# A change to a kernel

A Trainium2 kernel in raw Bass. Each change is traced through the code before it is run; then its result is given, and at the end why.

## The inputs

From the reference program:

~~~python
kernel_name = 'mk_cond_seq_d1_seqx_r4_e9ce3f'
~~~

The reference program's inputs, by name, type and shape:

~~~text
x: float32 [2, 1024, 288]
cond_1152: float32 [2, 288]
L0_cond_w_adaln: float32 [288, 1728]
L0_cond_b_adaln: float32 [1728]
L0_cond_w_qkv: float32 [288, 864]
L0_cond_b_qkv: float32 [864]
L0_cond_w_proj: float32 [288, 288]
L0_cond_b_proj: float32 [288]
L0_cond_w_gate: float32 [288, 4]
L0_cond_w1: float32 [4, 288, 1152]
L0_cond_b1: float32 [4, 1152]
L0_cond_w2: float32 [4, 1152, 288]
L0_cond_b2: float32 [4, 288]
~~~

## The kernel

This version passes the check below. Parts that the changes do not touch are left out, as marked.

~~~python
from contextlib import ExitStack
import concourse.bass as bass
from concourse import mybir
ALU = mybir.AluOpType
ACT = mybir.ActivationFunctionType
AX = mybir.AxisListType
F32 = mybir.dt.float32
F32R = mybir.dt.float32r
P = 128
B, N, C = 2, 1024, 288
T = B * N
NT = T // P
NH, HD = 16, 18
HP = 32
HA = HD + 1
GH = 4
NG = NH // GH
GG = B * NG
GC = GH * HD
HALF = N // 2
KT = N // P
QT = HALF // P
MOD = 6 * C
NE, H = 4, 1152
HT = H // P
CH = 512
NCH = T // CH
TCH = CH // P
EXPERT_WORDS = (3 + 2) * H + 2 * HT * C
REM = C - 2 * P
LN_EPS = 1e-6
SCALE = HD ** -0.5
SH_MSA, SC_MSA = 0, C
G_MSA, SH_MLP, SC_MLP, G_MLP = 0, C, 2 * C, 3 * C
PRODUCTS = [(0, 0, 0, 0), (0, 1, 0, 1), (0, 2, 0, 2), (0, 0, 1, 0), (0, 1, 1, 1), (1, 0, 0, 0), (1, 1, 0, 1)]
def f32(ap):
    return ap.bitcast(F32)
def split_weights(eng, hi, lo, raw, done):
    n = done[1]
    eng.tensor_copy(hi, raw).then_inc(done[0], 1)
    eng.wait_ge(done[0], n + 1)
    eng.tensor_tensor(lo, raw[:, 0:2], f32(hi[:, 0:2]), ALU.subtract).then_inc(done[0], 1)
    for i, q in enumerate((1, 3)):
        s = slice(q * HP, q * HP + REM)
        eng.wait_ge(done[0], n + 2 + i)
        eng.tensor_tensor(hi[s, 2], raw[s, 2], f32(hi[s, 2]), ALU.subtract).then_inc(done[0], 1)
    eng.wait_ge(done[0], n + 4)
def load_rows(eng, dst, w, sem):
    eng.dma_start(dst[:, 0:2], w[0:2 * P].rearrange("(k p) n -> p k n", p=P)).then_inc(sem, 16)
    for q in range(4):
# ... lines 51 to 57 stand in the diff
        if extra:
            extra(r)
def build_kernel(nc, x, cond, w_adaln, b_adaln, w_qkv, b_qkv, w_proj, b_proj, w_gate, w1, b1, w2, b2, out):
    outer = ExitStack()
    def sb(stack, name, shape, dt=F32):
        return stack.enter_context(nc.sbuf_tensor(name, shape, dt))
    def pb(stack, name, shape, dt=F32):
        return stack.enter_context(nc.psum_tensor(name, shape, dt))
    def sem(stack, name):
        return stack.enter_context(nc.semaphore(name))
    o_dram = nc.dram_tensor("o_scratch", (B, 2, P, QT, C), F32, kind="Internal").ap()
    xt = x.rearrange("b (t p) c -> p (b t) c", p=P)
    ot = out.rearrange("b (t p) c -> p (b t) c", p=P)
    outer.enter_context(nc.allow_non_contiguous_dma(reason="biases and the condition are laid out by column"))
    with outer:
        stretch = sb(outer, "stretch", [P, max(5 * T, EXPERT_WORDS)], F32R)
        x_hi = stretch[:, 0:3 * T].rearrange("p (k t) -> p k t", k=3)
        x_lo = stretch[:, 3 * T:5 * T].rearrange("p (k t) -> p k t", k=2)
        late = LateWeights(nc, sb, sem, outer, w_proj, b_proj, w_gate, w1, b1, w2, stretch)
        mod_late = sb(outer, "mod_late", [P, B, 4 * C])
        ident = sb(outer, "ident", [P, P])
        half_neg = sb(outer, "half_neg", [P, NT])
        setup_and_attention = ExitStack()
        with setup_and_attention:
            v_aug = sb(setup_and_attention, "v_aug", [P, NT, NH, HA])
            wqk = (sb(setup_and_attention, "wqk_raw", [P, 3, 2, GC]),
                   sb(setup_and_attention, "wqk_hi", [P, 3, 2, GH, HP], F32R),
                   sb(setup_and_attention, "wqk_lo", [P, 2, 2, GH, HP], F32R),
                   sb(setup_and_attention, "bqk", [P, GG, 2]),
                   sem(setup_and_attention, "w_ld"), sem(setup_and_attention, "w_split"),
                   sem(setup_and_attention, "bias_ld"))
            parts = sb(setup_and_attention, "parts", [P, 4, 2, HALF], F32R)
            late.stage_in(parts)
            setup(nc, sb, pb, sem, xt, cond, w_adaln, b_adaln, w_qkv, b_qkv, x_hi, x_lo, mod_late, ident, half_neg, v_aug,
                  wqk)
            attention(nc, sb, pb, sem, w_qkv, x_hi, x_lo, ident, v_aug, wqk, parts, o_dram, late)
        experts(nc, sb, pb, sem, xt, ot, o_dram, b2, mod_late, ident, half_neg, late)
def split_tiles(flat, hi_tiles, lo_tiles, n, at):
    mid, end = at + hi_tiles * n, at + (hi_tiles + lo_tiles) * n
    return (flat[:, at:mid].rearrange("p (k n) -> p k n", k=hi_tiles),
            flat[:, mid:end].rearrange("p (k n) -> p k n", k=lo_tiles))
class LateWeights:
    PIECE = 3 * P
    PIECES = 6
    def __init__(self, nc, sb, sem, outer, w_proj, b_proj, w_gate, w1, b1, w2, stretch):
        self.nc, self.w_proj, self.b_proj, self.w_gate, self.w1, self.b1, self.w2 = \
            nc, w_proj, b_proj, w_gate, w1, b1, w2
        self.wp_hi = sb(outer, "wp_hi", [P, 3, C], F32R)
        self.wp_lo = sb(outer, "wp_lo", [P, 2, C], F32R)
        self.wg_hi = sb(outer, "wg_hi", [P, 3, NE], F32R)
        self.wg_lo = sb(outer, "wg_lo", [P, 2, NE], F32R)
        self.bp_raw = sb(outer, "bp_raw", [2 * HP, C])
        self.bp = sb(outer, "bp", [2 * HP, C], F32R)
        self.ones = sb(outer, "ones", [2 * HP, P], F32R)
        self.b1c = sb(outer, "b1c", [P, NE, HT])
        self.b1_ld = sem(outer, "b1_ld")
        self.bp_zero = sem(outer, "bp_zero")
        self.bp_ld = sem(outer, "bp_ld")
        self.bp_ok = sem(outer, "bp_ok")
        self.wp_ld = sem(outer, "wp_ld")
        self.wg_ld = sem(outer, "wg_ld")
        self.wp_ok = sem(outer, "wp_ok")
        self.wg_ok = sem(outer, "wg_ok")
        self.piece_ld = [sem(outer, f"piece_ld{i}") for i in range(2)]
        self.piece_hi = sem(outer, "piece_hi")
        self.piece_step = sem(outer, "piece_step")
        self.piece_ok = sem(outer, "piece_ok")
        self.places = []
        self.add_place(stretch)
    def add_place(self, flat):
        self.places.append((split_tiles(flat, 3, 2, H, 0), split_tiles(flat, HT, HT, C, 5 * H)))
    def stage_in(self, parts):
        words = f32(parts[:].rearrange("p a b n -> p (a b n)"))
        n = 3 * self.PIECE
        self.raw0 = [words[:, i * n:(i + 1) * n].rearrange("p (k n) -> p k n", k=3) for i in range(2)]
        self.wp_raw = words[:, 2 * n:2 * n + 3 * C].rearrange("p (k n) -> p k n", k=3)
        self.wg_raw = words[:, 2 * n + 3 * C:2 * n + 3 * (C + NE)].rearrange("p (k n) -> p k n", k=3)
    def raw(self, e, i):
        return self.raw0[i % 2] if e == 0 else self.w_raw[:, i % 2]
    def load_biases(self, eng):
# ... lines 138 to 209 left out
def split_group_weights(eng, wqk, g):
    wqk_raw, wqk_hi, wqk_lo, _, w_ld, w_split, _ = wqk
# ... lines 212 to 223 left out
def setup(nc, sb, pb, sem, xt, cond, w_adaln, b_adaln, w_qkv, b_qkv, x_hi, x_lo, mod_late, ident, half_neg, v_aug,
          wqk):
    ctx = ExitStack()
    KC, KN = 96, 3
    wqk_raw, wqk_hi, wqk_lo, bqk, w_ld, _, bias_ld = wqk
    with ctx:
        mod_early = sb(ctx, "mod_early", [P, B, 2 * C])
        x_in = sb(ctx, "x_in", [P, NT, C])
# ... lines 232 to 240 left out
        stats = sb(ctx, "stats", [P, NT, 6])
        mv = sb(ctx, "mv", [P, NT, 2])
        veps = sb(ctx, "veps", [P, NT])
        rstd = sb(ctx, "rstd", [P, NT])
        shift = sb(ctx, "shift", [P, NT])
# ... lines 246 to 251 left out
        x_ld = [sem(ctx, f"x_ld{i}") for i in range(NT // 4)]
# ... lines 253 to 265 left out
        stat_ok = sem(ctx, "stat_ok")
# ... lines 267 to 283 left out
        def _(sp):
            for b in range(B):
                sp.dma_start(cond_t[:, :, b], cond[b].rearrange("(k p) -> p k", p=KC)).then_inc(cond_ld, 16)
            for part, cols in enumerate((slice(0, EARLY), slice(EARLY, MOD))):
# ... lines 288 to 291 left out
                if part == 0:
                    for i in range(0, NT, 4):
                        sp.dma_start(x_in[:, i:i + 4], xt[:, i:i + 4]).then_inc(x_ld[i // 4], 16)
# ... lines 295 to 303 left out
        def _(pool):
# ... lines 305 to 319 left out
            def add_shift(t):
# ... lines 321 to 323 left out
                nc.gpsimd.tensor_tensor(h[:, t % 4, 0:C], xm[:, t % 2], mod_early[:, t // KT, SH_MSA:SH_MSA + C],
                                        ALU.add).then_inc(h_ok, 1)
            rounds((2, add_shift))
# ... lines 327 to 329 left out
        def _(act):
# ... lines 331 to 335 left out
            def normalise(t):
# ... lines 337 to 339 left out
                nc.scalar.activation(xn[:, t % 2], x_in[:, t], ACT.Identity, scale=rstd[:, t:t + 1],
# ... lines 341 to 348 left out
            rounds((5, high_part), (3, remainder), (0, normalise))
        @block.vector
        def _(dve):
# ... lines 352 to 354 left out
            nc.vector.tensor_scalar(sig[:], sig[:], 1.0, None, ALU.add).then_inc(silu_step, 1)
# ... lines 356 to 363 left out
            def moments(b):
                for t in range(b * KT, (b + 1) * KT):
                    dve.wait_ge(x_ld[t // 4], 16)
                    nc.vector.bn_stats(stats[:, t], x_in[:, t]).then_inc(stat_ok, 1)
                for t in range(b * KT, (b + 1) * KT):
                    dve.wait_ge(stat_ok, t + 1)
                    nc.vector.bn_aggr(mv[:, t], stats[:, t]).then_inc(mv_ok, 1)
                s = slice(b * KT, (b + 1) * KT)
                dve.wait_ge(mv_ok, (b + 1) * KT)
                nc.vector.tensor_scalar(veps[:, s], mv[:, s, 1], LN_EPS, None, ALU.add).then_inc(veps_ok, 1)
            def shifts(b):
                s = slice(b * KT, (b + 1) * KT)
                dve.wait_ge(rstd_ok, b + 1)
                nc.vector.tensor_tensor(shift[:, s], mv[:, s, 0], rstd[:, s], ALU.mult).then_inc(shift_ok, 1)
                dve.wait_ge(shift_ok, 2 * b + 1)
                nc.vector.tensor_scalar(shift[:, s], shift[:, s], -1.0, None, ALU.mult).then_inc(shift_ok, 1)
            def modulation(i):
# ... lines 381 to 383 left out
                nc.vector.tensor_scalar(dst, mod_ps[i % 3][:, 0:C], 1.0 if j in (1, 4) else 0.0, None, ALU.add)\
# ... lines 385 to 405 left out
            def values(t):
                dve.wait_ge(v_mm, t + 1)
                nc.vector.tensor_tensor(v_aug[:, t, :, 0:HD], v_ps[t % 2][:, 0:C].rearrange("p (h d) -> p h d", d=HD),
                                        bv[:].rearrange("p (h d) -> p h d", d=HD), ALU.add).then_inc(v_ok, 1)
# ... lines 410 to 412 left out
            rounds((8, values), (6, low_parts), (1, scale), extra=late_modulation)
        @block.tensor
        def _(pe):
# ... lines 416 to 449 left out
            rounds((7, values), (4, transposes), extra=late_modulation)
# ... lines 451 to 455 left out
def plan(g):
    tiles, proj, rows, outs = ([[] for _ in range(STEPS)] for _ in range(4))
# ... lines 458 to 477 left out
def attention(nc, sb, pb, sem, w_qkv, x_hi, x_lo, ident, v_aug, wqk, parts, o_dram, late):
    ctx = ExitStack()
    with ctx:
# ... lines 481 to 529 left out
        def _(sp):
# ... lines 531 to 555 left out
            def store(g, half):
# ... lines 557 to 565 left out
            for g in range(GG):
# ... lines 567 to 570 left out
                else:
                    load_rows_of_max(g, 1)
                    store(g - 1, 1)
# ... lines 574 to 586 left out
                store(g, 0)
# ... lines 588 to 591 left out
            store(GG - 1, 1)
# ... lines 593 to 595 left out
        def _(pool):
# ... lines 597 to 616 left out
        def _(act):
# ... lines 618 to 663 left out
        def _(dve):
# ... lines 665 to 699 left out
            for g in range(GG):
                for tiles, _, row_turns, out_turns in zip(*plan(g)):
# ... lines 702 to 709 left out
        def _(pe):
# ... lines 711 to 752 left out
                half, kt, s = st // KT, st % KT, g % 2
                if kt == 0:
                    pe.wait_ge(rows_ld[half], 32 * (g + 1))
                for h in heads:
                    n = 64 * g + 4 * st + h
                    if not four_banks(g, st) or (st == WIDE and h < 2):
                        pe.wait_ge(exp_free, n + 1)
                    elif st == WIDE:
                        pe.wait_ge(max_free, 2 + 32 * GG)
                    else:
                        pe.wait_ge(exp_free, n - 1)
                    nc.tensor.matmul(score_bank(g, st, h), stack[s][:, h, 1, kt // QT, (kt % QT) * P:(kt % QT + 1) * P],
                                     stack[s][:, h, 0, half], start=True, stop=True).then_inc(score_mm, 1)
            def values(g, st):
                half, kt = st // KT, st % KT
                pe.wait_ge(exp_free, 2 + 64 * g + 4 * (st + 1))
                if kt == 0:
                    n = 2 * g + half
                    if isinstance(n, int) and n == 0:
                        pe.wait_ge(zero_ok, 1)
                    else:
                        pe.wait_ge(o_evac, n)
                tile = (g // NG) * KT + kt
                for h in range(GH):
                    mm = nc.tensor.matmul(o_ps[h * HP:h * HP + HA], v_aug[:, tile, (g % NG) * GH + h],
                                          probs[:, st % 2, h], start=(kt == 0), stop=(kt == KT - 1))
                mm.then_inc(pv_free, 1)
            for u in range(4):
                project(0, u)
            for m in range(MAXIMA):
                maximum(0, m)
                if m % 4 == 3:
                    project(1, m // 4)
            rows(0, 0)
            for m in range(MAXIMA, AHEAD):
                maximum(0, m)
            for g in range(GG):
                for st, (tiles, units, row_turns, out_turns) in enumerate(zip(*plan(g))):
                    if four_banks(g, st):
                        scores(g, st, range(GH))
                        values(g, st - 1)
                        for turn in out_turns:
                            outputs(*turn)
                        continue
                    scores(g, st, (0,))
                    for tile in tiles[:1]:
                        maximum(*tile)
                    scores(g, st, (1,))
                    if st >= 1:
                        values(g, st - 1)
                    elif g >= 1:
                        values(g - 1, STEPS - 1)
                    scores(g, st, (2,))
                    for tile in tiles[1:2]:
                        maximum(*tile)
                    scores(g, st, (3,))
                    for tile in tiles[2:]:
                        maximum(*tile)
                    for turn in row_turns:
                        rows(*turn)
                    for turn in out_turns:
                        outputs(*turn)
                    for unit in units:
                        project(*unit)
            values(GG - 1, STEPS - 1)
            outputs(GG - 1, 1)
def experts(nc, sb, pb, sem, xt, ot, o_dram, b2, mod_late, ident, half_neg, late):
    ctx = ExitStack()
    x1_dram = nc.dram_tensor("x1_scratch", (P, NT, C), F32, kind="Internal").ap()
    with ctx:
        late.w_raw = sb(ctx, "w_raw", [P, 2, 3, late.PIECE])
        x_hi = sb(ctx, "x2_hi", [P, 3, T], F32R)
        x_lo = sb(ctx, "x2_lo", [P, 2, T], F32R)
        b2b = sb(ctx, "b2b", [P, NE, C])
        gate_ps = pb(ctx, "gate_ps", [P, NT, NE])
        b2_ld = sem(ctx, "b2_ld")
        between(nc, sb, pb, sem, xt, o_dram, b2, x_hi, x_lo, mod_late, ident, half_neg, x1_dram, b2b,
                b2_ld, gate_ps, late)
        late.add_place(sb(ctx, "place1", [P, EXPERT_WORDS], F32R))
        mixture(nc, sb, pb, sem, ot, x_hi, x_lo, mod_late, x1_dram, b2b, b2_ld, gate_ps, late)
# ... lines 833 to 845 stand in the diff
        rstd = sb(ctx, "rstd2", [P, NT])
        xc = sb(ctx, "xc", [P, 3, C])
        xs = sb(ctx, "xs", [P, 3, C])
        h = sb(ctx, "h2", [P, 4, 3 * P])
        to_ps = [pb(ctx, f"to_ps{i}", [P, 3, P]) for i in range(3)]
# ... lines 851 to 858 stand in the diff
        olo_ok = sem(ctx, "olo_ok")
        y_mm = sem(ctx, "y_mm")
        gy_ok = sem(ctx, "gy_ok")
        x1_ok = sem(ctx, "x1_ok")
        stat_ok = sem(ctx, "stat_ok2")
        mv_ok = sem(ctx, "mv_ok2")
        veps_ok = sem(ctx, "veps_ok2")
        rstd_ok = sem(ctx, "rstd_ok2")
        xc_ok = sem(ctx, "xc_ok")
        xs_ok = sem(ctx, "xs_ok")
        h_ok = sem(ctx, "h_ok2")
        rem_ok = sem(ctx, "rem_ok2")
        tx_mm = sem(ctx, "tx_mm")
        hi_ok = sem(ctx, "hi_ok2")
        lo_ok = sem(ctx, "lo_ok2")
        gate_mm = sem(ctx, "gate_mm")
        block = ctx.enter_context(nc.Block())
        @block.sync
        def _(sp):
            def load(t):
                b, half, qt = t // KT, (t % KT) // QT, t % QT
                if t >= 4:
# ... lines 881 to 905 stand in the diff
                  .then_inc(rstd_ok, 1)
            def add_shift(t):
                pool.wait_ge(xs_ok, t + 1)
                if t >= 4:
                    pool.wait_ge(tx_mm, t - 3)
                nc.gpsimd.tensor_tensor(h[:, t % 4, 0:C], xs[:, t % 3], mod_late[:, t // KT, SH_MLP:SH_MLP + C],
                                        ALU.add).then_inc(h_ok, 1)
            rounds((12, add_shift), (10, root), (6, add_x))
        @block.scalar
        def _(act):
            def remainder(src, buf):
                rem = src[:, buf, 2 * P:C].unsqueeze(1).broadcast_to([P, 3, REM])
                return nc.scalar.copy(src[:, buf, C:3 * P].rearrange("p (q c) -> p q c", q=3), rem)
            def attn_remainder(t):
                act.wait_ge(o_ld[t % 4], 16 * (t // 4 + 1))
                remainder(o_in, t % 4).then_inc(orem_ok, 1)
            def attn_high(t):
                act.wait_ge(to_mm, t + 1)
                if t >= 3:
                    act.wait_ge(y_mm, t - 2)
                nc.scalar.copy(ot_hi[:, t % 3], to_ps[t % 3][:]).then_inc(ohi_ok, 1)
            def scale(t):
                act.wait_ge(xc_ok, t + 1)
                act.wait_ge(rstd_ok, t + 1)
                if t >= 3:
                    act.wait_ge(h_ok, t - 2)
                nc.scalar.activation(xs[:, t % 3], xc[:, t % 3], ACT.Copy, scale=rstd[:, t:t + 1]).then_inc(xs_ok, 1)
            def x_remainder(t):
                act.wait_ge(h_ok, t + 1)
                remainder(h, t % 4).then_inc(rem_ok, 1)
            def x_high(t):
                act.wait_ge(tx_mm, t + 1)
                nc.scalar.copy(x_hi[:, :, t * P:(t + 1) * P], tx_ps[t % 2][:]).then_inc(hi_ok, 1)
            rounds((15, x_high), (13, x_remainder), (11, scale), (2, attn_high), (0, attn_remainder))
        @block.vector
        def _(dve):
            def attn_low(t):
                dve.wait_ge(ohi_ok, t + 1)
                nc.vector.tensor_tensor(ot_lo[:, t % 3], to_ps[t % 3][:, 0:2], f32(ot_hi[:, t % 3, 0:2]), ALU.subtract)
                nc.vector.tensor_tensor(ot_hi[2 * HP:P, t % 3, 2], to_ps[t % 3][2 * HP:P, 2],
                                        f32(ot_hi[2 * HP:P, t % 3, 2]), ALU.subtract).then_inc(olo_ok, 1)
            def gate(t):
                dve.wait_ge(y_mm, t + 1)
                if t >= 2:
                    dve.wait_ge(x1_ok, t - 1)
                nc.vector.tensor_tensor(gy[:, t % 2], y_ps[t % 2][:, 0:C], mod_late[:, t // KT, G_MSA:G_MSA + C],
# ... lines 952 to 958 stand in the diff
            def variance_and_centre(t):
                dve.wait_ge(mv_ok, t + 1)
                if t >= 3:
# ... lines 962 to 968 stand in the diff
                s = slice(t * P, (t + 1) * P)
                dve.wait_ge(hi_ok, t + 1)
                nc.vector.tensor_tensor(x_lo[:, :, s], tx_ps[t % 2][:, 0:2], f32(x_hi[:, 0:2, s]), ALU.subtract)
                nc.vector.tensor_tensor(x_hi[2 * HP:P, 2, s], tx_ps[t % 2][2 * HP:P, 2], f32(x_hi[2 * HP:P, 2, s]),
                                        ALU.subtract).then_inc(lo_ok, 1)
            rounds((16, x_low), (9, variance_and_centre), (8, mean_and_variance), (7, moments),
                   (5, gate), (3, attn_low))
        @block.tensor
        def _(pe):
            def attn_transposes(t):
                pe.wait_ge(orem_ok, t + 1)
                if t >= 3:
                    pe.wait_ge(olo_ok, t - 2)
                for k in range(3):
                    mm = nc.tensor.transpose(to_ps[t % 3][:, k], o_in[:, t % 4, k * P:(k + 1) * P], ident[:])
                mm.then_inc(to_mm, 1)
            def project(t):
                pe.wait_ge(olo_ok, t + 1)
                if t == 0:
                    pe.wait_ge(late.wp_ok, 4)
                    pe.wait_ge(late.bp_ok, 4)
                if t >= 2:
                    pe.wait_ge(gy_ok, t - 1)
                nc.tensor.matmul(y_ps[t % 2][:, 0:C], late.ones[:], late.bp[:], start=True, stop=False)
                for i, (xs, xk, ws, wk) in enumerate(PRODUCTS):
                    mm = nc.tensor.matmul(y_ps[t % 2][:, 0:C], (ot_hi, ot_lo)[xs][:, t % 3, xk],
                                          (late.wp_hi, late.wp_lo)[ws][:, wk],
                                          start=False, stop=(i == 6))
                mm.then_inc(y_mm, 1)
            def x_transposes(t):
                pe.wait_ge(rem_ok, t + 1)
                if t >= 2:
                    pe.wait_ge(lo_ok, t - 1)
                for k in range(3):
                    mm = nc.tensor.transpose(tx_ps[t % 2][:, k], h[:, t % 4, k * P:(k + 1) * P], ident[:])
                mm.then_inc(tx_mm, 1)
            def gate(t):
                pe.wait_ge(lo_ok, t + 1)
                if t == 0:
                    pe.wait_ge(late.wg_ok, 4)
                for i, (xs, xk, ws, wk) in enumerate(PRODUCTS):
                    mm = nc.tensor.matmul(gate_ps[:, t], (x_hi, x_lo)[xs][:, xk, t * P:(t + 1) * P],
                                          (late.wg_hi, late.wg_lo)[ws][:, wk], start=(i == 0), stop=(i == 6))
                mm.then_inc(gate_mm, 1)
            rounds((17, gate), (14, x_transposes), (4, project), (1, attn_transposes))
def mixture(nc, sb, pb, sem, ot, x_hi, x_lo, mod_late, x1_dram, b2b, b2_ld, gate_ps, late):
    ctx = ExitStack()
    RING = 3
    LAG = 2
    assert HT % RING == 0
    with ctx:
        hid = sb(ctx, "hid", [P, RING, CH])
        hid_hi = sb(ctx, "hid_hi", [P, RING, CH], F32R)
        hid_lo = sb(ctx, "hid_lo", [P, RING, CH], F32R)
        acc = sb(ctx, "acc", [P, NT, C])
        part = sb(ctx, "part", [P, TCH, C])
        x1 = sb(ctx, "x1_in", [P, 2, C])
        gated = sb(ctx, "gated", [P, 2, C])
        res = sb(ctx, "res", [P, 2, C])
        logits = sb(ctx, "logits", [P, NT, NE])
        beats = sb(ctx, "beats", [P, NT, NE, NE])
        rank = sb(ctx, "rank", [P, NT, NE])
        top = sb(ctx, "top", [P, NT])
        shifted = sb(ctx, "shifted", [P, NT, NE])
        weight = sb(ctx, "weight", [P, NT, NE])
        kept = sb(ctx, "kept", [P, NT, NE])
        wsum = sb(ctx, "wsum", [P, NT])
        winv = sb(ctx, "winv", [P, NT])
        cw = sb(ctx, "cw", [P, NT, NE])
        h_ps = [pb(ctx, f"h_ps{i}", [P, CH]) for i in range(RING)]
        y_ps = [pb(ctx, f"e_ps{i}", [P, 512]) for i in range(TCH)]
        logits_ok = sem(ctx, "logits_ok")
        top_ok = sem(ctx, "top_ok")
        shifted_ok = sem(ctx, "shifted_ok")
        gexp_ok = sem(ctx, "gexp_ok")
        beats_ok = sem(ctx, "beats_ok")
        rank_ok = sem(ctx, "rank_ok")
        kept_ok = sem(ctx, "kept_ok")
        wsum_ok = sem(ctx, "wsum_ok")
        winv_ok = sem(ctx, "winv_ok")
# ... lines 1049 to 1070 left out
        def _(sp):
# ... lines 1072 to 1074 left out
            for t in range(NT):
                if t >= 2:
                    sp.wait_ge(res_ok, t - 1)
                sp.dma_start(x1[:, t % 2], x1_dram[:, t]).then_inc(x1_ld[t % 2], 16)
# ... lines 1079 to 1081 left out
            sp.wait_ge(res_ok, NT)
            sp.dma_start(ot[:, NT - 1], res[:, (NT - 1) % 2]).then_inc(out_st[(NT - 1) % 2], 16)
            for i in range(2):
                sp.wait_ge(out_st[i], 16 * NT // 2)
        @block.gpsimd
        def _(pool):
            pool.sem_inc(add_ok, TCH)
            for e in range(NE):
                for c in range(NCH):
# ... lines 1091 to 1095 left out
                    for t in range(TCH):
                        tile = TCH * c + t
                        n = NT * e + tile
                        pool.wait_ge(bias_ok, n + 1)
                        pool.wait_ge(part_ok, TCH + n + 1)
                        nc.gpsimd.tensor_tensor(acc[:, tile], acc[:, tile], part[:, t], ALU.add).then_inc(add_ok, 1)
        @block.scalar
        def _(act):
# ... lines 1104 to 1124 left out
        def _(dve):
# ... lines 1126 to 1132 left out
            for i in range(NE):
                for js, beat in ((slice(0, i), ALU.is_gt), (slice(i + 1, NE), ALU.is_ge)):
                    if js.stop > js.start:
                        nc.vector.tensor_tensor(beats[:, :, js, i],
                                                logits[:, :, i:i + 1].broadcast_to([P, NT, js.stop - js.start]),
# ... lines 1138 to 1140 left out
            nc.vector.tensor_tensor(shifted[:], logits[:], top[:].unsqueeze(2).broadcast_to([P, NT, NE]),
                                    ALU.subtract).then_inc(shifted_ok, 1)
            dve.wait_ge(beats_ok, compared)
            nc.vector.tensor_reduce(rank[:], beats[:], AX.X, ALU.add).then_inc(rank_ok, 1)
# ... lines 1145 to 1149 left out
            nc.vector.tensor_reduce(wsum[:], kept[:], AX.X, ALU.add).then_inc(wsum_ok, 1)
# ... lines 1151 to 1153 left out
            nc.vector.tensor_tensor(cw[:], kept[:], winv[:].unsqueeze(2).broadcast_to([P, NT, NE]),
# ... lines 1155 to 1157 left out
            def finish(tile):
                n = NT * (NE - 1) + tile
# ... lines 1160 to 1166 left out
                nc.vector.tensor_tensor(res[:, tile % 2], gated[:, tile % 2], x1[:, tile % 2], ALU.add)\
                  .then_inc(res_ok, 1)
            for e in range(NE):
                def chunk(c, n, e=e):
                    for ht in range(HT):
# ... lines 1172 to 1178 left out
                        if 3 <= ht < 3 + TCH:
# ... lines 1180 to 1183 left out
                            else:
                                dve.wait_ge(add_ok, TCH + n * TCH + t + 1 - NT)
                                nc.vector.scalar_tensor_tensor(out=acc_t, in0=b2b[:, e], scalar=cw_t, in1=acc_t,
                                                               op0=ALU.mult, op1=ALU.add).then_inc(bias_ok, 1)
# ... lines 1188 to 1190 left out
            for t in range(NT - TCH, NT):
                finish(t)
        @block.tensor
        def _(pe):
# ... lines 1195 to 1241 left out
~~~

## The check

Each version is built for the chip and then run in the instruction-level simulator with its race detector on. The run must end, and the outputs must be finite and agree with the reference within bounds. A version can fail by a data race, a semaphore race, a deadlock, NaN or inf, wrong values, a read of memory that it has not written, or a refusal by the build. The simulator fills memory that was never written with NaN and refuses most reads of bytes that still belong to an earlier tile.

## Change 1, to the kernel above

~~~diff
--- before.py
+++ after.py
@@ -51,7 +51,7 @@
         eng.dma_start(dst[q * HP:q * HP + REM, 2], w[2 * P:C]).then_inc(sem, 16)
 LOADS = 5
 def rounds(*stages, extra=None):
-    for r in range(NT + max(d for d, _ in stages)):
+    for r in range(min(d for d, _ in stages), NT + max(d for d, _ in stages)):
         for d, stage in stages:
             if 0 <= r - d < NT:
                 stage(r - d)
@@ -833,13 +833,14 @@
 def between(nc, sb, pb, sem, xt, o_dram, b2, x_hi, x_lo, mod_late, ident, half_neg, x1_dram, b2b,
             b2_ld, gate_ps, late):
     ctx = ExitStack()
+    DEEP = 6
     with ctx:
         o_in = sb(ctx, "o_in", [P, 4, 3 * P])
-        x_in = sb(ctx, "xr", [P, 4, C])
+        x_in = sb(ctx, "xr", [P, DEEP, C])
         ot_hi = sb(ctx, "ot_hi", [P, 3, 3, P], F32R)
         ot_lo = sb(ctx, "ot_lo", [P, 3, 2, P], F32R)
         gy = sb(ctx, "gy", [P, 2, C])
-        x1 = sb(ctx, "x1", [P, 4, C])
+        x1 = sb(ctx, "x1", [P, DEEP, C])
         stats = sb(ctx, "stats2", [P, 2, 6])
         mv = sb(ctx, "mv2", [P, 4, 2])
         veps = sb(ctx, "veps2", [P, NT])
@@ -851,8 +852,8 @@
         y_ps = [pb(ctx, f"y_ps{i}", [P, 512]) for i in range(2)]
         tx_ps = [pb(ctx, f"tx_ps{i}", [P, 3, P]) for i in range(2)]
         o_ld = [sem(ctx, f"o_ld{i}") for i in range(4)]
-        xr_ld = [sem(ctx, f"xr_ld{i}") for i in range(4)]
-        x1_st = [sem(ctx, f"x1_st{i}") for i in range(4)]
+        xr_ld = [sem(ctx, f"xr_ld{i}") for i in range(DEEP)]
+        x1_st = [sem(ctx, f"x1_st{i}") for i in range(DEEP)]
         orem_ok = sem(ctx, "orem_ok")
         to_mm = sem(ctx, "to_mm")
         ohi_ok = sem(ctx, "ohi_ok")
@@ -881,25 +882,25 @@
                     sp.wait_ge(to_mm, t - 3)
                 sp.dma_start(o_in[:, t % 4, 0:C], o_dram[b, half, :, qt]).then_inc(o_ld[t % 4], 16)
             def load_x(t):
-                if t >= 4:
-                    sp.wait_ge(x1_ok, t - 3)
-                sp.dma_start(x_in[:, t % 4], xt[:, t]).then_inc(xr_ld[t % 4], 16)
+                if t >= DEEP:
+                    sp.wait_ge(x1_ok, t - DEEP + 1)
+                sp.dma_start(x_in[:, t % DEEP], xt[:, t]).then_inc(xr_ld[t % DEEP], 16)
             def store(t):
                 sp.wait_ge(x1_ok, t + 1)
-                sp.dma_start(x1_dram[:, t], x1[:, t % 4]).then_inc(x1_st[t % 4], 16)
-            rounds((7, store), (2, load_x), (0, load))
+                sp.dma_start(x1_dram[:, t], x1[:, t % DEEP]).then_inc(x1_st[t % DEEP], 16)
+            rounds((9, store), (2, load_x), (-2, load))
             sp.dma_start(b2b[:], b2.rearrange("(a e) n -> a e n", a=1).broadcast_to([P, NE, C])).then_inc(b2_ld, 16)
-            for i in range(4):
-                sp.wait_ge(x1_st[i], 16 * (NT // 4))
+            for i in range(DEEP):
+                sp.wait_ge(x1_st[i], 16 * len(range(i, NT, DEEP)))
         @block.gpsimd
         def _(pool):
             def add_x(t):
                 pool.wait_ge(gy_ok, t + 1)
-                pool.wait_ge(xr_ld[t % 4], 16 * (t // 4 + 1))
-                if t >= 4:
-                    pool.wait_ge(x1_st[t % 4], 16 * (t // 4))
-                    pool.wait_ge(xc_ok, t - 3)
-                nc.gpsimd.tensor_tensor(x1[:, t % 4], x_in[:, t % 4], gy[:, t % 2], ALU.add).then_inc(x1_ok, 1)
+                pool.wait_ge(xr_ld[t % DEEP], 16 * (t // DEEP + 1))
+                if t >= DEEP:
+                    pool.wait_ge(x1_st[t % DEEP], 16 * (t // DEEP))
+                    pool.wait_ge(xc_ok, t - DEEP + 1)
+                nc.gpsimd.tensor_tensor(x1[:, t % DEEP], x_in[:, t % DEEP], gy[:, t % 2], ALU.add).then_inc(x1_ok, 1)
             def root(t):
                 pool.wait_ge(veps_ok, t + 1)
                 nc.gpsimd.tensor_tensor(rstd[:, t:t + 1], veps[:, t:t + 1], half_neg[:, t:t + 1], ALU.pow)\
@@ -952,7 +953,7 @@
                                         ALU.mult).then_inc(gy_ok, 1)
             def moments(t):
                 dve.wait_ge(x1_ok, t + 1)
-                nc.vector.bn_stats(stats[:, t % 2], x1[:, t % 4]).then_inc(stat_ok, 1)
+                nc.vector.bn_stats(stats[:, t % 2], x1[:, t % DEEP]).then_inc(stat_ok, 1)
             def mean_and_variance(t):
                 dve.wait_ge(stat_ok, t + 1)
                 nc.vector.bn_aggr(mv[:, t % 4], stats[:, t % 2]).then_inc(mv_ok, 1)
@@ -962,7 +963,7 @@
                     dve.wait_ge(xs_ok, t - 2)
                 nc.vector.tensor_scalar(veps[:, t:t + 1], mv[:, t % 4, 1:2], LN_EPS, None, ALU.add)\
                   .then_inc(veps_ok, 1)
-                nc.vector.scalar_tensor_tensor(out=xc[:, t % 3], in0=x1[:, t % 4], scalar=mv[:, t % 4, 0:1],
+                nc.vector.scalar_tensor_tensor(out=xc[:, t % 3], in0=x1[:, t % DEEP], scalar=mv[:, t % 4, 0:1],
                                                in1=mod_late[:, t // KT, SC_MLP:SC_MLP + C],
                                                op0=ALU.subtract, op1=ALU.mult).then_inc(xc_ok, 1)
             def x_low(t):
~~~

### Trace

1. Hunks in order.
- `rounds` now starts at `min(d for d, _ in stages)` instead of 0. This affects every caller, including those that pass `extra`.
- `DEEP = 6`. `x_in` ("xr") and `x1` grow from 4 to 6 slots, and `xr_ld` and `x1_st` from 4 to 6 semaphores.
- SP side: `load_x` and `store` use `t % DEEP`. The offsets become `(9, store), (2, load_x), (-2, load)`. The final wait uses `len(range(i, NT, DEEP))`.
- Pool side: `add_x` uses the new slots and thresholds on `xr_ld`, `x1_st`, `xc_ok`.
- Vector side: `moments` and `variance_and_centre` read `x1[:, t % DEEP]`.

2. Range of `rounds` on SP: min is -2 and max is 9, so r runs from -2 to 24 with NT = 16. r=-2 gives load(0); r=-1 load(1); r=0 load(2); r=1 load(3); r=2 load_x(0), load(4); r=9 store(0), load_x(7), load(11). Load(15) is at r=13, load_x(15) at r=17, store(15) at r=24. All 16 trips of each stage occur.

3. Does the new start drop any stage call elsewhere? A stage with offset d first acts at r=d, and min d is the smallest such r, so no stage call is lost in `rounds((2, add_shift))`, in `rounds((17, gate), ..., (1, attn_transposes))`, or in the others.

4. Does it drop an `extra(r)` call? It can. In `setup`, the vector call has offsets 8, 6, 1, so `late_modulation(0)` no longer happens. The tensor call has offsets 7, 4, so `late_modulation(0)` to `late_modulation(3)` no longer happen. If the tensor body emitted a late unit at r below 4 while the vector body waits for it, the vector queue would stall. Both `late_modulation` bodies are left out, so which r they act on cannot be settled. The late weights are DMAed only after the x tiles (`part == 0` issues the x loads before part 1). That makes work at r of 0 to 3 less natural but proves nothing. This remains an open risk.

5. Is the `x_in` slot overwritten too early? For t=6, `sp.wait_ge(x1_ok, t - DEEP + 1)` is x1_ok >= 1, meaning add_x(0), the only reader of slot 0, has completed. For t=15 it is x1_ok >= 10, meaning add_x(9), slot 3, which matches 15 % 6 = 3. Closed by that wait.

6. Values of `xr_ld`. add_x(6) waits xr_ld[0] >= 32; load_x(0) and load_x(6) supply 16 each. load_x(6) is issued only after add_x(0), which had itself waited xr_ld[0] >= 16. Two DMAs are therefore never in flight on one semaphore, the hazard the Trainium skill's DMA page describes. add_x(15) waits xr_ld[3] >= 48, supplied by tiles 3, 9, 15.

7. Is `x1` overwritten while it is still read? Its readers are the store, `bn_stats` and the `scalar_tensor_tensor` into xc. add_x(6) waits x1_st[0] >= 16, which is store(0) landed, and xc_ok >= 1, which is xc(0) done. xc(0) follows `dve.wait_ge(mv_ok, t + 1)`, whose bn_aggr waited stat_ok, so `bn_stats` has finished too. add_x(15) waits x1_st[3] >= 32 (stores 3 and 9) and xc_ok >= 10 (xc(9)). All three readers of the old slot are covered.

8. The final store wait: i=0 to 3 gives 3 stores, i.e. 48 (for i=3: 3, 9, 15). i=4 and 5 give 2, i.e. 32 (5, 11). The totals are 12 + 4 = 16 stores. Every threshold is reachable, and all stores have landed before the block ends.

9. Does reading ahead overwrite `o_in`? load(t) still waits to_mm >= t-3, so load(4) needs transposes(0) complete. attn_remainder(0) writes the slot before those transposes, via orem_ok. o_ld[t % 4] is likewise consumed before it is raised again. The ring keeps 4 slots; only the position in the SP queue moved.

10. Deadlock, SP queue. Round r holds store(r-9), load_x(r-2), load(r+2) in order, needing x1_ok >= r-8, x1_ok >= r-7 (once r >= 8), to_mm >= r-1. Start: load(4) at r=2 comes after load_x(0) and waits transposes(0), which need only load(0). At r=8, load_x(6) needs x1(0), and load(10) needs transposes(6). By then loads 0 to 9 and load_x 0 to 5 have been issued.
Can x1(0) come first? On Pool, add_x(0) is in round 6 and nothing precedes it. It needs gy(0), from project(0), attn_low(0), attn_high(0). ACT reaches attn_high(0) in round 2, after attn_remainder(1), which needs only load(1).

11. Middle trip, t=10. add_x(10) stands on Pool behind add_shift(4) and root(6). add_shift(4) needs xs(4). ACT runs scale(4) in round 15, after attn_remainder(14) in round 14. That needs load(14), in SP round 12. Ahead of it stand store(3), wanting x1_ok 4, load_x(10), wanting x1_ok 5, and to_mm >= 11, i.e. transposes(10). None wants x1(10).
Transposes(10) on the tensor queue follow project(7), which needs gy(5), itself held by x1_ok >= 4. That is no cycle either. add_x(10) also wants store(4), issued in SP round 13, where its need is x1_ok 5. The order is satisfiable.

12. Tail: add_x(15) wants store(9), at SP round 18. By then load_x(15) (r=17) wanted x1_ok >= 10 and store(8) x1_ok >= 9. These are earlier than x1(15). store(15) at r=24 wants x1_ok 16, after which nothing remains on SP but b2b and the waits. No cycle.

13. Space and legality. Growth is 2 × 2 × 288 × 4 = 4608 bytes per partition. Outer tensors come to about 62 KB, the experts tensors to about 55 KB, `between` to about 43 KB. That is about 160 KB against roughly 208 KiB usable on trn2. Four semaphores are added. Engines and dtypes of the operands are unchanged; Pool still touches only SBUF.

14. Do any old `% 4` indices of x1 or x_in remain? The printed users of x1 are `add_x`, `store`, `moments`, `variance_and_centre`, all moved to DEEP. `mv[:, t % 4]` is separate and keeps 4 slots, and `stats` keeps 2. `mixture` reads `x1_dram`, filled for every t.

15. Weighing. The ring change is consistent throughout, and the queue order admits progress. The riskiest new access is add_x(t) overwriting `x1[:, t % DEEP]`, closed by `pool.wait_ge(x1_st[t % DEEP], 16 * (t // DEEP))` together with the xc_ok wait. The one open point is the `extra` calls lost at small r. If they carried work, a hang in `setup` would be expected, but the printed lines do not show it. The forecast is a pass.

Verdict before the run: it passes the check (chance of passing: 70 in 100).

### Result

The version deadlocked.

~~~text
DeadlockException: Deadlock detected!
simulate(): machine quiescent with 48 timeline(s) still parked — deadlock:
  core 0 I-113: parked on SemWait { wait: SyncWait { sync_type: semaphore, id: 140, ant_name: Some("xm_ok"), wait_mode: sem_ge_imm, wait_value: Some(2), wait_reg: None }, receive_overhead_ns: 35 }
  core 0 I-185: parked on SemWait { wait: SyncWait { sync_type: semaphore, id: 140, ant_name: Some("xm_ok"), wait_mode: sem_ge_imm, wait_value: Some(2), wait_reg: None }, receive_overhead_ns: 8 }
  core 0 I-387: parked on SemWait { wait: SyncWait { sync_type: semaphore, id: 131, ant_name: Some("mod_mm"), wait_mode: sem_ge_imm, wait_value: Some(6), wait_reg: None }, receive_overhead_ns: 7 }
[cut]
~~~

## Trying a fix

Step 4 named this fault. The cut message shows waits for `mod_mm` at 6 and `xm_ok` at 2. Likely, the tensor body's skipped `late_modulation` calls held the missing `mod_mm` work. `rounds` must begin at 0 unless an offset is negative.

~~~diff
--- before.py
+++ after.py
@@ -52,5 +52,5 @@
 LOADS = 5
 def rounds(*stages, extra=None):
-    for r in range(min(d for d, _ in stages), NT + max(d for d, _ in stages)):
+    for r in range(min(0, min(d for d, _ in stages)), NT + max(d for d, _ in stages)):
         for d, stage in stages:
             if 0 <= r - d < NT:
~~~

Every printed call without a negative offset again starts at r = 0, so each `extra` gets its original rounds. The SP call in `between` still starts at -2 and issues `load(0)` there. The first fault stopped the run in `setup`, so the six-slot rings have not been tested; their counts and queue order close on paper. The patch adds no storage or semaphore. An untested space total is the remaining risk, and a pass is likely. Chance of passing: 91 in 100.

The patched version passed the check.

The pass, set against the deadlock, shows that the run needs at least some of the `extra` calls that the new start left out; it was not run on a chip. The patch cures the fault: the `extra` calls are back and the start at -2 for `(-2, load)` stays, so nothing of the change is given up. The tie of `mod_mm` to the tensor body's skipped calls was a guess at left-out lines, and no run shows which skipped call mattered. The try was wrong to call the space total untested: change 1 had already been built and had reached the simulator with the same tensors.

## Why change 1 failed

The rule that decides the case comes from the code: a wait whose increments are never issued cannot end. Before the change, `range(NT + max(...))` protected these calls by giving each engine's `extra` every round from 0, whatever its smallest offset. The Trainium skill's page on debugging hangs lists unsatisfiable semaphore waits as a cause, so a chip would likely hang too (not run).

The trace in hindsight. Step 4 found the place, counted the lost calls correctly and left them as an open risk. The misjudgement is in step 15, which let them go with "the printed lines do not show it" and forecast a pass. The late loading of weights was weak reassurance, as step 4 itself said; load order does not decide in which rounds `extra` emits instructions. The printed code argued the other way: `late_modulation` was passed on both engines, and one engine lost a single call while the other lost four. That asymmetry deserved more weight than a 70 for passing.

Step 1 says that the new start affects every caller, but a call whose smallest offset is 0, such as the scalar one with `(0, normalise)`, keeps its rounds. Step 3 holds for stages only. Steps 5 to 9 agree with the pass of the patched version, which keeps those lines.

To carry over. When a shared scheduling helper changes its loop bounds, list for each caller the calls that any per-round callback not tied to a stage would lose, and take each as lost work until its body shows that it does nothing in that round. Unequal counts between engines are no fault in themselves: before the change the vector call had 24 rounds and the tensor call 23.
